# A change to a kernel

A Trainium2 kernel in raw Bass. Each change is traced through the code before it is run; then its result is given, and at the end why.

## The inputs

From the reference program:

~~~python
kernel_name = 'mk_adaln_d1_jaxref_r4_91c680'
~~~

The reference program's inputs, by name, type and shape:

~~~text
L0_attn_x: float32 [16, 512, 256]
L0_attn_Wq: float32 [512, 256]
L0_attn_Wkv_down: float32 [64, 256]
L0_attn_Wk_up: float32 [512, 64]
L0_attn_Wv_up: float32 [512, 64]
L0_attn_Wo: float32 [256, 512]
L0_ffn_Wr: float32 [256, 8]
L0_ffn_br: float32 [8]
L0_ffn_W1: float32 [8, 256, 1024]
L0_ffn_b1: float32 [8, 1024]
L0_ffn_W2: float32 [8, 1024, 256]
L0_ffn_b2: float32 [8, 256]
L0_ffn_gamma: float32 [256]
L0_ffn_beta: float32 [256]
L0_ffn_token_mask: int32 [4, 512]
L0_c: float32 [16, 256]
L0_wmod: float32 [256, 1536]
~~~

## The kernel

This version passes the check below. Parts that the changes do not touch are left out, as marked.

~~~python
import math
# ... lines 2 to 8 stand in the diff
NB, T, D = 16, 512, 256
H, R = 8, 64
KC = D // P
TC = T // P
NT = NB * T
NCH = NT // P
E, F = 8, 1024
CAP = -(-NT * 5 // (E * 4))
BLK = 256
SPARES = BLK
EPS = 1e-5
# ... lines 20 to 26 stand in the diff
class Stream:
    def __init__(self, sem, per, step, base):
        self.sem, self.per, self.step, self.base = sem, per, step, base
    def done(self, ins):
        ins.then_inc(self.sem, self.step)
    def wait(self, eng, b, k):
        value = b * (self.per * self.step) + (k + 1) * self.step + self.base
        if not isinstance(value, int) or value > self.base:
            eng.wait_ge(self.sem, value)
def start(eng, streams):
    for stream in streams:
        if stream.base:
            eng.sem_inc(stream.sem, stream.base)
# ... lines 40 to 43 left out
        self.sem, self.parity = sem, parity
    def done(self, ins):
        ins.then_inc(self.sem, 16)
    def wait(self, eng, b):
        eng.wait_ge(self.sem, b * 8 + (16 - 8 * self.parity))
class Chain:
    def __init__(self, eng, sem):
        self.eng, self.sem, self.n = eng, sem, 0
# ... lines 52 to 59 left out
def build_program(nc, ap, out):
    top = ExitStack()
    with top:
        def sb(name, shape, dt=F32, ctx=top):
            return ctx.enter_context(nc.sbuf_tensor(name, shape, dt))
        def sem(name, ctx=top):
            return ctx.enter_context(nc.semaphore(name))
        PS = top.enter_context(nc.psum_tensor("PS", [P, 8, 512], F32))
        h2_dram = nc.dram_tensor("h2_rows", [NT + SPARES, D + E], F32).ap()
        acc_dram = nc.dram_tensor("acc_rows", [NT + SPARES, D], F32).ap()
        mod_dram = nc.dram_tensor("mod_rows", [NB, 5, D], F32).ap()
        m = dict(PS=PS, h2_dram=h2_dram, acc_dram=acc_dram, mod_dram=mod_dram)
        m["X1"] = sb("X1", [P, NCH, D])
        m["IDENT"] = sb("IDENT", [P, P])
        m["LOGITS"] = sb("LOGITS", [P, NCH, E])
        m["SAME"], m["LOWER"] = sb("SAME", [P, P]), sb("LOWER", [P, P])
        for k, shape in (("RANK8", [P, E]), ("IOT", [P, P]), ("SPARE", [P, E * CAP // P]), ("TOK1", [P, 2, NCH]), ("ECOL", [P, 1]),
                         ("PIDX", [P, 1]), ("LOW8", [P, 1]), ("NEED", [P, BASE - 1]), ("NBLEV", [P, NBLV]),
                         ("LEVEL", [P, NDIG, BASE]), ("STEP", [P, NDIG, BASE]), ("MOVE", [P, NDIG, BASE])):
            m[k] = sb(k, shape)
        with ExitStack() as attn:
            def sba(name, shape, dt=F32):
                return sb(name, shape, dt, attn)
            for k, shape, dt in (
# ... lines 84 to 88 left out
                    ("SA", [P, KC, NB], F32), ("CA1", [P, KC, NB], F32),
                    ("K2", [P, 2, T], F32R), ("Q2", [P, H, T], F32R),
# ... lines 91 to 94 left out
        m["GBG"], m["s_gbg"] = sb("GBG", [P, NB, D]), sem("tgbg")
        m["INFO"], m["GATEp"] = sb("INFO", [1, 3 * E + 2], I32), sb("GATEp", [P, 7])
        m["s_w1"], m["s_w2"], m["s_b"] = Stream(sem("fw1"), 1, 16, 0), Stream(sem("fw2"), 1, 16, 0), sem("fb")
        with nc.Block() as block:
            with ExitStack() as kept:
                def sbk(name, shape, dt=F32):
                    return sb(name, shape, dt, kept)
                m["IDX"] = sbk("IDX", [P, E * CAP // P], U32)
# ... lines 103 to 111 left out
def attention(nc, ap, m, sem, sb):
    PS, IDENT, X1, LOGITS = m["PS"], m["IDENT"], m["X1"], m["LOGITS"]
    AH, AL, DH, DL, GH, GL, WR, BR = (m[k] for k in ("AH", "AL", "DH", "DL", "GH", "GL", "WR", "BR"))
    x_rows = ap["L0_attn_x"].rearrange("b (c p) n -> p (b c) n", p=P)
    NHI, NLO = sb("NHI", [P, KC, T], F32R), sb("NLO", [P, KC, T], F32R)
    MODB = sb("MODB", [P, 4, D])
    K1, K2 = sb("K1", [P, 2, T], F32R), m["K2"]
    V1, ONE = m["V1"], m["ONE"]
    Q1, Q2 = sb("Q1", [P, H, T], F32R), m["Q2"]
    NMAX, MROW = sb("NMAX", [P, 2, 2 * TC]), sb("MROW", [2 * TC, P], F32R)
    PF, SF = sb("PF", [P, 2 * TC, T]), sb("SF", [P, 2, 2, T])
    SPAN = (NB - 4) * TC * D
    def late(offset, *shape, rows=P):
        size = math.prod(shape)
        assert offset + size <= SPAN
        flat = X1[0:rows, 4 * TC:NCH, :].rearrange("p c n -> p (c n)")[:, offset:offset + size]
        if len(shape) == 2:
            return flat.rearrange("p (j n) -> p j n", j=shape[0])
        return flat
    WQ, WK, WD = late(0, H, D, rows=R), late(2048, H, R, rows=R), late(2560, D, rows=R)
    C, SG, ST = late(2816, D, rows=NB), late(3072, D, rows=NB), late(3328, KC, NB)
    DIFF, DIFM = late(3360, P).bitcast(I32), late(3488, P).bitcast(I32)
# ... lines 134 to 140 stand in the diff
    modt_ps = PS[:, 1, 0:4 * NB].rearrange("p (j b) -> p j b", j=4)
    wdt_ps = PS[:, 2, 0:KC * R].rearrange("p (k r) -> p k r", k=KC)
    def pair_ps(j):
        return PS[:, 3 * (j // 2), (j % 2) * D:(j % 2 + 1) * D]
    s_c, s_wmt, s_wa, s_wm, s_wo, s_gb, s_wr = (sem(x) for x in ("s_c", "s_wmt", "s_wa", "s_wm", "s_wo", "s_gb", "s_wr"))
    s_id, s_zero, s_const, s_keypad, s_pad, s_diff, s_mask = (sem(x) for x in ("s_id", "s_zero", "s_const", "s_keypad", "s_pad", "s_diff", "s_mask"))
# ... lines 147 to 151 left out
    XF, RDEN = sb("XF", [P, T]), sb("RDEN", [P, T // 32])
    XH, XL = sb("XH", [P, H // 2, T], F32R), sb("XL", [P, H // 2, T], F32R)
    XN1, H2 = sb("XN1", [P, TC, D]), sb("H2", [P, TC, D])
    LTF = sb("LTF", [P, T])
    YT = sb("YT", [P, 2, D])
    NF, H2T = sb("NF", [P, KC, T]), sb("H2T", [P, TC, KC, P])
# ... lines 158 to 162 left out
    def S(name, per, step=1, base=1):
        streams.append(Stream(sem(name), per, step, base))
# ... lines 165 to 180 left out
    s_mdma, m["s_h2out"] = S("mdma", H // 2, 16), S("h2out", 2, 16)
    s_h2out = m["s_h2out"]
    def st_bank(n):
        return PS[:, n % 2, :]
    def mx_bank(n):
        return PS[:, 2 + n % 2, :]
    def num_bank(p):
        return PS[:, 4 + p % 2, :]
# ... lines 189 to 218 left out
    def exists(b):
        return not isinstance(b, int) or 0 <= b < NB
    def job_bank(job):
        return PS[:, 6 + banks[job], :]
    def final(b):
        return isinstance(b, int) and b == NB - 1
    final_den, FINAL_PROJ = mx_bank(0), (0, 1, 3, 4)
    s_hmul2, s_hadd2 = sem("hmul2"), sem("hadd2")
    def proj_bank(b, job):
        return PS[:, FINAL_PROJ[job[1]], :] if final(b) else job_bank(job)
# ... lines 229 to 242 left out
    def batches(eng, body, first=3, looped=NB - 6):
# ... lines 244 to 249 left out
        for b in range(first + looped, NB + 2):
            body(b, b % 2)
    with nc.Block() as block:
        @block.sync
        def _(sp):
            def load_x(b, par, row):
                sp.dma_start(X1[:, bass.ds(row, TC), :], x_rows[:, bass.ds(row, TC), :]
                             ).then_inc(s_xin[par].sem, 16)
# ... lines 258 to 268 left out
            for j, name in enumerate(("L0_ffn_gamma", "L0_ffn_beta")):
                sp.dma_start(GB[:, j, :], ap[name].partition_broadcast(NB)).then_inc(s_gb, 16)
# ... lines 271 to 273 left out
            for row in range(NT, NT + SPARES, P):
                sp.dma_start(m["h2_dram"][row:row + P, :], ZERO).then_inc(s_out, 16)
                sp.dma_start(m["acc_dram"][row:row + P, :], ZERO[:, 0:D]).then_inc(s_out, 16)
            def body(b, par):
                if not (isinstance(b, int) and b == -2) and exists(b + 3):
                    row = snap(sp, (b + 3) * TC)
                    s_stat[0].wait(sp, b + 1, 2 * TC - 1)
                    load_x(b + 3, 1 - par, row)
                for n in range(UNITS):
# ... lines 283 to 297 left out
                    for _, pb in due((MOD_AT,), b, n):
                        row = snap(sp, pb)
                        s_gbb.wait(sp, pb - 1, TC - 1)
                        sp.dma_start(MODB[:, :, :], m["mod_dram"][bass.ds(row, 1), 0:4, :].rearrange("a j n -> (a j) n").partition_broadcast(P)
                                     ).then_inc(s_modin[(par - MOD_AT // UNITS) % 2].sem, 16)
            batches(sp, body)
        @block.gpsimd
        def _(pool):
            pool.memset(IDENT[:, :], 0.0).then_inc(s_id, 1)
            pool.wait_ge(s_id, 1)
            pool.affine_select(out=IDENT[:, :], in_=IDENT[:, :], compare_op=ALU.not_equal, fill=1.0, base=0,
                               pattern=[[-1, P]], channel_multiplier=1).then_inc(s_id, 1)
# ... lines 310 to 314 left out
            pool.iota(DIFF, pattern=[[1, P]], base=P, channel_multiplier=-1).then_inc(s_diff, 1)
# ... lines 316 to 318 left out
            def norm_scale(b):
# ... lines 320 to 322 left out
                cols, k, st = slice(0 if new else TC, 2 * TC if old else TC), scale_of(b), s_norm
                mean, var = MV[:, cols, 0], MV[:, cols, 1]
                v, y, t, nmr = (x[:, cols] for x in (NV, NY, NTMP, NB1))
                eps, half, one5, neg1 = (x[:, cols] for x in (EPSC, HALF, ONE5, NEG1))
# ... lines 327 to 363 left out
            def routing_constants():
                n = [0]
                def link(ins):
                    ins.then_inc(s_rc, 1)
                    n[0] += 1
                    pool.wait_ge(s_rc, n[0])
                f32 = dict(allow_small_or_imprecise_dtypes=True)
                RANK8, IOT, SPARE, TOK1, NEED, NBLEV = (m[x] for x in ("RANK8", "IOT", "SPARE", "TOK1", "NEED", "NBLEV"))
                LEVEL, STEP, MOVE = (m[x] for x in ("LEVEL", "STEP", "MOVE"))
                link(pool.iota(RANK8[:, :], pattern=[[-1, E]], base=E, channel_multiplier=0, **f32))
                link(pool.iota(ECOLI, pattern=[[0, 1]], base=0, channel_multiplier=1))
                link(pool.iota(m["PIDX"][:, :], pattern=[[0, 1]], base=0, channel_multiplier=1, **f32))
# ... lines 376 to 388 stand in the diff
                link(pool.tensor_tensor(COUNT, COUNT, SIGN, ALU.mult))
                link(pool.memset(MID2[:, :, 0:BY_DVE + 1], 0.0))
                for half in range(2):
                    link(pool.memset(MID2[:, half, BY_DVE + 1:], 0.5 * weight(NDIG // 2 * (half + 1) - 1)))
                link(pool.memset(NEED[:, 0:BY_DVE], float(CAP)))
                link(pool.memset(NEED[:, BY_DVE:], float(2 * CAP - NT)))
                for j, blocks in enumerate((0, 0, 2, 3, 4)):
                    link(pool.memset(NBLEV[:, j:j + 1], float(2 * blocks * BLK - NT)))
                for d in range(NDIG):
                    link(pool.tensor_scalar(STEP[:, d, :], SIGN, weight(d), None, ALU.mult))
                    link(pool.tensor_scalar(LEVEL[:, d, :], COUNT, weight(d), None, ALU.mult))
                for half in range(2):
                    rows = slice(NDIG // 2 * half, NDIG // 2 * (half + 1))
                    link(pool.tensor_tensor(LEVEL[:, rows, :], LEVEL[:, rows, :],
                                            MID2[:, half:half + 1, :].broadcast_to([P, NDIG // 2, BASE]), ALU.add))
# ... lines 404 to 407 left out
            def body(b, par):
                for n in range(UNITS):
# ... lines 410 to 420 left out
                    for job in [x for x in ORDER if x[0] == "n1t" and (at_slot(x) + LAG["n1t"]) % UNITS == n]:
                        idx, jb = job[1], b + job[2]
                        if exists(jb):
                            s_nhi.wait(pool, jb, idx)
                            s_q.wait(pool, jb - 1, 3)
                            s_nlo.done(pool.tensor_tensor(NLO[:, idx, :], NF[:, idx, :], NHI[:, idx, :].bitcast(F32),
                                                          ALU.subtract))
                    if n % 8 == (XH_AT + 1) % 8:
                        xb, p = unit(b, n - XH_AT - 1)
                        p = p // 8
                        if exists(xb) and not (final(xb) and p == H // 2 - 1):
                            s_xhi.wait(pool, xb, p)
                            s_proj.wait(pool, xb - 1, TC - 1)
                            s_xlo.done(pool.tensor_tensor(XL[:, p, :], XF[:, :], XH[:, p, :].bitcast(F32), ALU.subtract))
# ... lines 435 to 448 left out
            s_xn2.wait(pool, NB - 1, TC - 1)
            for c in range(TC):
                add_beta(NB - 1, c)
        @block.scalar
        def _(act):
# ... lines 454 to 456 left out
            for j in range(2):
                act.activation(DH[:, :, j * R:(j + 1) * R], wdt_ps, ACT.Copy).then_inc(s_aset, 1)
            act.activation(C[:, 0:1], C[:, 1:2], ACT.Exp)
            def body(b, par):
                for n in range(UNITS):
                    at = (b, n) if isinstance(b, int) else None
                    if at == (-1, 8):
                        act.wait_ge(s_pset, A_DONE)
                        for k in range(KC):
                            act.activation(AH[:, k, :], PS[:, 4 + k, :], ACT.Copy, scale=float(R) ** -0.5).then_inc(s_aset, 1)
                        act.wait_ge(s_dset, SA_DONE)
                    if at == (-1, 12):
                        act.wait_ge(s_pset, WOT_T)
                        for j in range(2):
                            act.activation(WOT[:, 2 * j:2 * j + 2, :], PS[:, 3 * j, :].rearrange("p (j n) -> p j n", j=2),
                                           ACT.Copy).then_inc(s_aset, 1)
                    if at == (-1, 13):
                        act.wait_ge(s_pset, G_DONE)
                        for j in range(2):
                            act.activation(GH[:, 2 * j:2 * j + 2, :], PS[:, 3 * j, :].rearrange("p (j n) -> p j n", j=2),
                                           ACT.Copy).then_inc(s_aset, 1)
                    if at == (-1, 26):
                        act.wait_ge(s_pset, MODS)
                        for j, raw in ((0, PS[0:NB, 1, 0:D]), (2, PS[0:NB, 1, D:2 * D]), (1, PS[0:NB, 0, 0:D]), (4, PS[0:NB, 0, D:2 * D])):
                            act.activation(MR[:, j, :], raw, ACT.Copy).then_inc(s_aset, 1)
# ... lines 482 to 486 left out
                    for job, odds in [(job, odds) for job in ORDER for odds, lag in ACTS.get(job[0], ()) if (at_slot(job) + lag) % UNITS == n]:
# ... lines 488 to 493 left out
                        jp = (par + off) % 2
                        if kind == "mrow":
                            s_mt.wait(act, jb, idx)
                            s_mdma.wait(act, jb, idx - 1)
                            s_mrow.done(act.activation(MROW[:, :], bank[0:2 * TC, 0:P], ACT.Copy))
                        elif kind == "q":
                            s_q.wait(act, jb, idx)
                            s_st.wait(act, jb - 1, 8 * idx + 7)
                            for odd in odds:
                                for half in range(2):
                                    s_qhi.done(act.activation(Q1[half * R:(half + 1) * R, 2 * idx + odd, :],
                                                              bank[odd * R:(odd + 1) * R, :], ACT.Copy))
                        elif kind == "lat":
                            s_lat.wait(act, jb, 0)
                            s_st.wait(act, jb - 2, UNITS - 1)
                            s_latc.done(act.activation(K1[0:R, jp, :], bank[0:R, :], ACT.Copy))
                            s_vt.wait(act, jb - 1, 0)
                            s_latc.done(act.activation(LTF[:, :], bank, ACT.Copy))
                            s_latc.wait(act, jb, 0)
                            s_latc.done(act.activation(K2[0:R, jp, :], K1[0:R, jp, :].bitcast(F32), ACT.Copy))
                        elif kind == "vt":
                            s_vt.wait(act, jb, 0)
                            s_pv.wait(act, jb - 2, TC * (H // 2) - 1)
                            s_v.done(act.activation(V1[:, jp, :, :],
                                                      bank.rearrange("p (c r) -> p c r", c=TC)[:, :, 0:R], ACT.Copy))
                        elif kind == "n1t":
                            s_n1t.wait(act, jb, idx)
                            s_nlo.wait(act, jb - 1, idx)
                            s_nf.done(act.activation(NF[:, idx, :], bank, ACT.Identity,
                                                     bias=m["SA"][:, idx, bass.ds(jb, 1)], scale=m["CA1"][:, idx, bass.ds(jb, 1)]))
# ... lines 524 to 541 left out
                    for c, pb in due(XN2_AT, b, n):
                        s_norm.wait(act, scale_of(pb + 1), NORM_OPS - 1)
                        s_h2out.wait(act, pb - 1, 1)
# ... lines 545 to 556 left out
        def _(dve):
# ... lines 558 to 642 left out
            def body(b, par):
                pb, pp, nb = b - 1, 1 - par, b + 2
                for n in range(UNITS):
# ... lines 646 to 719 left out
                    for c, nb in due([x - 2 * UNITS for x in STAT_AT], b, n) if at is None or b != -1 else [(c, 1) for c in range(TC) if n == 13]:
                        if c == 0:
                            s_xin[par].wait(dve, nb)
# ... lines 723 to 725 left out
        def _(pe):
# ... lines 727 to 770 left out
            def body(b, par):
                for n in range(UNITS):
# ... lines 773 to 800 left out
                    if exists(tb):
                        (p, odd, c), kp = split(u), (par + (n + 1) // UNITS) % 2
# ... lines 803 to 808 left out
                        keys = slice(c * P, (c + 1) * P)
# ... lines 810 to 812 left out
                    if exists(tb):
                        h, c, kp = u // TC, u % TC, (par + (n + AHEAD) // UNITS) % 2
# ... lines 815 to 819 left out
                    for job in JOBS.get(n, []):
# ... lines 821 to 826 left out
                        jp = (par + off) % 2
# ... lines 828 to 830 left out
                        elif kind == "q":
                            s_nhi.wait(pe, jb, KC - 1)
                            s_nlo.wait(pe, jb, KC - 1)
                            cols = slice(2 * idx * R, 2 * (idx + 1) * R)
                            for k in range(KC):
                                last = hi_lo_matmul(pe, bank, (AH[:, k, cols], AL[:, k, cols]),
# ... lines 837 to 877 left out
                    if n % 4 == PV_AT % 4:
                        tb, u = unit(b, n - PV_AT)
                        if exists(tb):
                            p, vp = u // 8, (par + (n - PV_AT) // UNITS) % 2
# ... lines 882 to 912 left out
def route(nc, ap, m, sem, sb, block):
    PS, IDENT, LOGITS = m["PS"], m["IDENT"], m["LOGITS"]
    NS = NCH // TC
    SLOTC = E * CAP // P
    RING = 8
    STEPS = 2 * NCH // RING
    FAR = 4.0 * NT
    EQ, OH1, OH2, L2 = (sb(x, [P, NCH, E]) for x in ("EQ", "OH1", "OH2", "L2"))
    KEY = sb("KEY", [P, TC, NS, E])
    M1, M2, I1, I2, EX, W1, W2, DEN = (sb(x, [P, NCH]) for x in ("M1", "M2", "I1", "I2", "EX", "W1", "W2", "DENr"))
    HI, LO, LOW, SGN, EQT, RANK, SEL, SCAN, DST, ZT = (
        sb(x, [P, T]) for x in ("HI", "LO", "LOW", "SGN", "EQT", "RANK", "SEL", "SCAN", "DST", "ZT"))
    SAME, LOWER, ONES, BEFORE = m["SAME"], m["LOWER"], sb("ONES", [P, P]), sb("BEFORE", [P, P])
    RANK8, IOT, SPARE, TOK1, ECOL, PIDX, LOW8 = (m[x] for x in ("RANK8", "IOT", "SPARE", "TOK1", "ECOL", "PIDX", "LOW8"))
    LEVEL, STEP, MOVE, NEED, NBLEV = (m[x] for x in ("LEVEL", "STEP", "MOVE", "NEED", "NBLEV"))
    CAND, CNTS, NEXTC = sb("CAND", [P, 2, BASE]), sb("CNTS", [P, BASE - 1]), sb("NEXTC", [P, BASE])
    PASS, DIG = sb("PASS", [P, BASE - 1]), sb("DIG", [P, 1])
# ... lines 930 to 971 stand in the diff
        pool.tensor_scalar(PICK[:, :], IOT[:, 0:E], PRIOR[:, 0:1], OVER[:, 0:1], ALU.is_equal, ALU.mult).then_inc(s_nbp, 1)
        pool.tensor_scalar(LASTB[:, :], BLOCKS[:, :], -1.0, None, ALU.add).then_inc(s_nbp, 1)
        pool.wait_ge(s_nbp, 3)
        for j, which in enumerate((PIDX, LASTB, FIRSTB)):
            pool.tensor_scalar(TABLE[:, j * E:(j + 1) * E], PICK[:, :], which[:, :], None, ALU.mult).then_inc(s_nbp, 1)
            pool.wait_ge(s_nbp, 4 + j)
        pool.tensor_scalar(TABLE[:, 3 * E:3 * E + 1], OVER[:, 0:1], 1.0, None, ALU.mult).then_inc(s_nbp, 1)
# ... lines 979 to 992 stand in the diff
        act.wait_ge(s_pool, POOL_CONSTS)
        act.activation(SGN[:, :], HI[:, :], ACT.Sign, bias=ONES[:, 0:1], accum_out=ASG[:, :]).then_inc(s_asg, 1)
        def blocks(d):
            if d == 1:
                act.wait_ge(s_nbt, 1)
                act.activation(TOTAL[:, :], asg_ps, ACT.Copy).then_inc(s_nba, 1)
            if d == 2:
                act.wait_ge(s_nbt, 2)
                act.activation(PRIOR[:, :], prior_ps, ACT.Copy, accum_out=FIRSTB[:, :]).then_inc(s_nba, 1)
                act.activation(JUNKB[:, :], OVER[:, :], ACT.Copy, accum_out=BLOCKS[:, :]).then_inc(s_nba, 1)
        for d in range(NDIG):
            if d % (NDIG // 2) == 0:
                act.wait_ge(s_split, 3 if d else 1)
            act.wait_ge(s_db, d + 1)
            for j in range(BY_DVE + 1, BASE):
                act.activation(JUNK[j - 1][:, :], (LOW if d >= NDIG // 2 else HI)[:, :], ACT.Sign, bias=CAND[:, d % 2, j:j + 1],
                               accum_out=CNTS[:, j - 1:j]).then_inc(s_cnta, 1)
# ... lines 1010 to 1022 stand in the diff
        sp.dma_start(m["B1R"][:, :], ap["L0_ffn_b1"].rearrange("e (f p) -> (e f) p", p=P)).then_inc(m["s_b"], 16)
        sp.dma_start(m["B2"][:, :, :], ap["L0_ffn_b2"].partition_broadcast(P)).then_inc(m["s_b"], 16)
        sp.dma_start(m["GBG"][:, :, :], m["mod_dram"][:, 4, :].partition_broadcast(P)).then_inc(m["s_gbg"], 16)
        sp.wait_ge(s_key, TC)
        rows = m["h2_dram"][0:NT, D:D + E].rearrange("(c q p) e -> q p c e", p=P, q=TC)
        for q in range(TC):
            sp.dma_start(rows[q], KEY[:, q, :, :]).then_inc(s_tab, 16)
        sp.wait_ge(s_info, 1)
# ... lines 1031 to 1037 left out
    def _(pe):
# ... lines 1039 to 1044 left out
        for d in range(NDIG):
            pe.wait_ge(s_cnt, BY_DVE * (d + 1))
            pe.wait_ge(s_cnta, (BASE - 1 - BY_DVE) * (d + 1))
            pe.matmul(cnt_ps, SAME[:, :], CNTS[:, :], start=True, stop=True).then_inc(s_sum, 1)
            if d == 1:
                pe.wait_ge(s_pool, BEFORE_AT)
# ... lines 1051 to 1057 left out
        pe.wait_ge(s_tot, 1)
        pe.matmul(tot_ps, SAME[:, :], CNT[:, 3:4], start=True, stop=True)
        pe.matmul(off_ps, LOWER[:, :], CNT[:, 2:3], start=True, stop=True).then_inc(s_sum, 1)
        pe.wait_ge(s_tot, 2)
        pe.matmul(off_ps, LOWER[:, :], CNT[:, 5:6], start=True, stop=True).then_inc(s_sum, 1)
        pe.wait_ge(s_tot, 3)
# ... lines 1064 to 1079 stand in the diff
        def link(ins):
            ins.then_inc(s_dve, 1)
            n[0] += 1
            dve.wait_ge(s_dve, n[0])
        rank8 = RANK8[:, :].unsqueeze(1).broadcast_to([P, NCH, E])
        link(dve.tensor_reduce(M1[:, :], LOGITS[:, :, :], AX.X, ALU.max))
        link(dve.tensor_tensor(EQ[:, :, :], LOGITS[:, :, :], by_expert(M1[:, :]), ALU.is_equal))
        link(dve.tensor_tensor(EQ[:, :, :], EQ[:, :, :], rank8, ALU.mult))
        link(dve.tensor_reduce(I1[:, :], EQ[:, :, :], AX.X, ALU.max))
        link(dve.tensor_tensor(OH1[:, :, :], rank8, by_expert(I1[:, :]), ALU.is_equal))
        link(dve.scalar_tensor_tensor(out=L2[:, :, :], in0=OH1[:, :, :], scalar=-3.0e38, in1=LOGITS[:, :, :],
                                      op0=ALU.mult, op1=ALU.add))
        link(dve.tensor_reduce(M2[:, :], L2[:, :, :], AX.X, ALU.max))
        link(dve.tensor_tensor(DEN[:, :], M2[:, :], M1[:, :], ALU.subtract))
        dve.sem_inc(s_dd, 1)
        link(dve.tensor_tensor(EQ[:, :, :], L2[:, :, :], by_expert(M2[:, :]), ALU.is_equal))
        link(dve.tensor_tensor(EQ[:, :, :], EQ[:, :, :], rank8, ALU.mult))
        link(dve.tensor_reduce(I2[:, :], EQ[:, :, :], AX.X, ALU.max))
        link(dve.tensor_tensor(OH2[:, :, :], rank8, by_expert(I2[:, :]), ALU.is_equal))
# ... lines 1099 to 1106 left out
        dve.wait_ge(s_pool, POOL_CONSTS)
# ... lines 1108 to 1111 left out
        m["s_h2out"].wait(dve, NB - 1, 1)
# ... lines 1113 to 1118 left out
        def digit(d):
            half, par, last = d // (NDIG // 2), d % 2, d % (NDIG // 2) == NDIG // 2 - 1
            dve.wait_ge(s_db, d + 1)
            for j in range(1, BY_DVE + 1):
                dve.tensor_scalar(JUNK[j - 1][:, :], (HI, LOW)[half][:, :], CAND[:, par, j:j + 1], None, ALU.is_ge, ALU.add,
                                  accum_out=CNTS[:, j - 1:j]).then_inc(s_cnt, 1)
            dve.tensor_tensor(NEXTC[:, :], CAND[:, par, :], MOVE[:, d, :], ALU.add).then_inc(s_ab, 1)
# ... lines 1126 to 1129 left out
            if d == 6:
                dve.wait_ge(s_nbt, 3)
                dve.tensor_copy(m["INFO"][:, :], table_ps[0:1, :]).then_inc(s_info, 1)
# ... lines 1133 to 1136 left out
            dve.scalar_tensor_tensor(out=CAND[:, 1 - par, :], in0=STEP[:, d, :], scalar=DIG[:, :], in1=NEXTC[:, :],
# ... lines 1138 to 1142 left out
        dve.scalar_tensor_tensor(out=LOW[:, :], in0=HI[:, :], scalar=CAND[:, NDIG // 2 % 2, 0:1], in1=LO[:, :], op0=ALU.subtract,
# ... lines 1144 to 1150 left out
        link(dve.tensor_scalar(EQT[:, :], LOW[:, :], thr, None, ALU.is_equal, ALU.add, accum_out=CNT[:, 2:3]))
# ... lines 1152 to 1155 left out
        link(dve.scalar_tensor_tensor(out=RANK[:, :], in0=SGN[:, :], scalar=FAR, in1=SCAN[:, :], op0=ALU.mult, op1=ALU.add))
        dve.wait_ge(s_sum, NDIG + 1)
        link(dve.tensor_scalar(CNT[:, 4:5], tot_ps, 0.5, float(CAP - NT // 2), ALU.mult, ALU.add))
        link(dve.tensor_tensor(CNT[:, 4:5], CNT[:, 4:5], off_ps, ALU.subtract))
# ... lines 1160 to 1164 left out
        link(dve.scalar_tensor_tensor(out=DST[:, :], in0=SCAN[:, :], scalar=CNT[:, 6:7], in1=SEL[:, :],
                                      op0=ALU.add, op1=ALU.mult))
# ... lines 1167 to 1169 left out
        def to_integers(j):
            link(dve.tensor_scalar(DI[:, j, :], D12[:, j, :], float(BIG), None, ALU.add))
# ... lines 1172 to 1174 left out
        def to_floats(j):
            dve.wait_ge(s_dv, 4 * j + 2)
            dve.tensor_copy(AF[:, j, :], AI[:, j, :]).then_inc(s_dv, 1)
            dve.tensor_copy(BF[:, j, :], BI[:, j, :]).then_inc(s_dv, 1)
            dve.wait_ge(s_dv, 4 * j + 4)
        def second(j):
            if j == 0:
                link(dve.tensor_tensor(EQ[:, :, :], by_tok, by_expert(D12[:, 0, :]), ALU.is_equal))
            elif j == 1:
                link(dve.scalar_tensor_tensor(out=EQ[:, :, :], in0=EQ[:, :, :], scalar=float(BIG), in1=by_tok,
# ... lines 1185 to 1189 left out
            elif j == 4:
                to_places(1)
            elif j == 5:
                to_floats(1)
        link(dve.tensor_reduce(D12[:, 0, :], by_tok, AX.X, ALU.min))
# ... lines 1195 to 1215 stand in the diff
        streams.append(Stream(sem(name), per, step, base))
        return streams[-1]
    FC, BT = F // P, BLK // P
    x = {}
    for k, per in (("w1h", 2), ("w2h", 1), ("w1l", 2), ("w2l", 1)):
# ... lines 1221 to 1223 left out
    x["gx"], x["sc"], x["tok"] = S("fgx", 1, 16 * BT, 0), S("fsc", BT, 16, 0), S("ftok", 4)
# ... lines 1225 to 1227 left out
    m["xs"], m["xstreams"], m["s_init"], m["s_idx"] = x, streams, sem("finit"), sem("fidx")
# ... lines 1229 to 1233 left out
def half_of_inner(j):
    return slice(j * (F // 2), (j + 1) * (F // 2))
def high_weights_1(act, m, a):
    m["s_w1"].wait(act, a, 0)
    for j in range(2):
        cols = half_of_inner(j)
        m["xs"]["w1h"].done(act.activation(m["W1H"][:, :, cols], m["W1F"][:, :, cols], ACT.Copy))
def high_weights_2(act, m, a):
    m["s_w2"].wait(act, a, 0)
    m["xs"]["w2h"].done(act.activation(m["W2H"][:, :, :], m["W2F"][:, :, :], ACT.Copy))
def low_weights_1(dve, m, a, j):
    cols = half_of_inner(j)
    m["xs"]["w1h"].wait(dve, a, j)
    m["xs"]["w1l"].done(dve.tensor_tensor(m["W1L"][:, :, cols], m["W1F"][:, :, cols], m["W1H"][:, :, cols].bitcast(F32), ALU.subtract))
# ... lines 1248 to 1252 left out
def first_scatter(pool, m):
    start(pool, m["xstreams"])
    s_init = m["s_init"]
    for k in ("TOKP", "TOKG", "TOKS", "TOKN"):
        pool.iota(m[k][:, :].bitcast(I32), pattern=[[P, BLK // P]], base=NT, channel_multiplier=1).then_inc(s_init, 1)
    pool.memset(m["YS"][:, :, :], 0.0).then_inc(s_init, 1)
    pool.memset(m["GATEp"][:, :], 0.0).then_inc(s_init, 1)
    pool.memset(m["NOUGHT"][:, :], 0).then_inc(s_init, 1)
    pool.wait_ge(s_init, 7)
    scatter(pool, m)
def experts(nc, ap, m, sem, sb, block):
    PS, IDENT, IDX, INFO = m["PS"], m["IDENT"], m["IDX"], m["INFO"]
# ... lines 1265 to 1278 left out
    s_w1h, s_w2h, s_w1l, s_w2l, s_gx, s_sc, s_tok = (m["xs"][x] for x in ("w1h", "w2h", "w1l", "w2l", "gx", "sc", "tok"))
# ... lines 1280 to 1282 left out
    xt_bank = PS[:, 0, :]
    xt = xt_bank.rearrange("p (k n) -> p k n", k=KC)
    def h_bank(f):
        return PS[:, 1 + f % 4, 0:BLK]
    def y_bank(t):
        return PS[:, 5 + t, 0:D]
# ... lines 1289 to 1313 left out
    def _(pool):
# ... lines 1315 to 1324 left out
        def block(e, a, g, k):
# ... lines 1326 to 1329 left out
            s_tok.done(pool.tensor_copy(TOKN[:, :], IDX[:, bass.ds(e * (CAP // P) + k * BT, BT)]))
# ... lines 1331 to 1340 left out
        m["s_h2out"].wait(pool, NB - 1, 1)
        def first(e, a, g):
            pool.wait_ge(m["s_idx"], 1)
        each(pool, first, block, block)
        total = pool.value_load(INFO[0:1, 3 * E + 1:3 * E + 2], min_val=2, max_val=E * MAXB)
        for late in range(2):
            g = total + late
# ... lines 1348 to 1355 left out
    def _(act):
# ... lines 1357 to 1363 left out
        act.activation(B1[:, :], xt_bank[:, 0:E * FC], ACT.Copy).then_inc(s_b1, 1)
# ... lines 1365 to 1422 left out
    def _(pe):
# ... lines 1424 to 1430 left out
        def mm1(g, f):
            s_gelu.wait(pe, g, f - 4)
            cols = slice(f * P, (f + 1) * P)
# ... lines 1434 to 1471 left out
def last_norm(nc, out, m, sem, sb, block):
    X1, PS, GBG, s_gbg = m["X1"], m["PS"], m["GBG"], m["s_gbg"]
    GROUPS = (2, 4, 4, 4, 2)
    FIRST = [sum(GROUPS[:j]) * TC for j in range(len(GROUPS) + 1)]
    STEPS, VAR_DONE, PAIRS, BANKS = 10, 6, NCH // 2, 8
    A = sb("A", [P, NCH, D])
    S6 = sb("S6", [P, NCH, 6])
    VAR, DEL, SUM, Y, TMP, NMR = (sb(x, [P, NCH]) for x in ("VAR", "DELt", "SUMt", "Yr", "TMP", "NMR"))
    GATE, HALF = sb("GATEt", [P, NB]), sb("HALFt", [P, NCH])
    s_half = sem("thalf")
    s_in, s_first = [sem(f"tin{b}") for b in range(NB)], [sem(f"tfirst{c}") for c in range(TC)]
# ... lines 1483 to 1490 left out
    def _(sp):
# ... lines 1492 to 1502 left out
        sp.wait_ge(s_out, 16 * NB)
    @block.vector
    def _(dve):
# ... lines 1506 to 1513 left out
        def step(j, k):
            cols = slice(FIRST[j], FIRST[j + 1])
# ... lines 1516 to 1520 left out
            elif k == 1:
                dve.tensor_tensor(d, mean_e, mean_o, ALU.subtract).then_inc(s_step, 1)
            elif k == 2:
                dve.wait_ge(s_step, STEPS * j + 1)
                dve.scalar_tensor_tensor(out=v, in0=m2_o, scalar=1.0 / D, in1=t, op0=ALU.mult, op1=ALU.add).then_inc(s_step, 1)
            elif k == 3:
                dve.wait_ge(s_step, STEPS * j + 3)
# ... lines 1528 to 1530 left out
            elif k == 5:
                dve.wait_ge(s_step, STEPS * j + 4)
# ... lines 1533 to 1536 left out
            elif k == 7:
                dve.wait_ge(s_step, STEPS * j + 7)
                dve.scalar_tensor_tensor(out=t, in0=t, scalar=-0.5, in1=v, op0=ALU.mult, op1=ALU.mult).then_inc(s_step, 1)
            elif k == 8:
                dve.wait_ge(s_step, STEPS * j + 8)
                dve.scalar_tensor_tensor(out=y, in0=t, scalar=1.5, in1=y, op0=ALU.add, op1=ALU.mult).then_inc(s_step, 1)
            elif k == 9:
                dve.wait_ge(s_step, STEPS * j + 9)
                dve.scalar_tensor_tensor(out=nmr, in0=s, scalar=-0.5, in1=y, op0=ALU.mult, op1=ALU.mult).then_inc(s_step, 1)
        def scale(q):
            dve.wait_ge(s_xn, 2 * q + 2)
            dve.tensor_tensor(A[:, 2 * q:2 * q + 2, :], pair_bank(q).rearrange("p (c n) -> p c n", c=2),
                              GBG[:, 2 * q // TC:2 * q // TC + 1, :].broadcast_to([P, 2, D]), ALU.mult).then_inc(s_mul, 1)
        dve.wait_ge(s_gbg, 16)
        for j in range(len(GROUPS) + 2):
# ... lines 1552 to 1555 left out
            early, late = slots * 3 // 8, slots - slots * 11 // 16
# ... lines 1557 to 1572 left out
    def _(act):
        for j in range(len(GROUPS)):
            act.wait_ge(s_step, STEPS * (j + 1))
            for c in range(FIRST[j], FIRST[j + 1]):
                if c % 2 == 0 and c // 2 >= BANKS:
                    act.wait_ge(s_mul, c // 2 - BANKS + 1)
                act.activation(pair_bank(c // 2)[:, c % 2 * D:(c % 2 + 1) * D], A[:, c, :], ACT.Identity,
                               scale=Y[:, c:c + 1], bias=NMR[:, c:c + 1]).then_inc(s_xn, 1)
    @block.gpsimd
    def _(pool):
        pool.memset(HALF[:, :], -0.5).then_inc(s_half, 1)
        pool.wait_ge(s_half, 1)
        def power(j):
            cols = slice(FIRST[j], FIRST[j + 1])
            pool.wait_ge(s_step, STEPS * j + VAR_DONE)
            pool.tensor_tensor(Y[:, cols], VAR[:, cols], HALF[:, cols], ALU.pow).then_inc(s_pow, 1)
# ... lines 1589 to 1609 left out
~~~

## The check

Each version is built for the chip and then run in the instruction-level simulator with its race detector on. The run must end, and the outputs must be finite and agree with the reference within bounds. A version can fail by a data race, a semaphore race, a deadlock, NaN or inf, wrong values, a read of memory that it has not written, or a refusal by the build. The simulator fills memory that was never written with NaN and refuses most reads of bytes that still belong to an earlier tile.

## Change 1, to the kernel above

~~~diff
--- before.py
+++ after.py
@@ -2,7 +2,7 @@
 from contextlib import ExitStack
 import concourse.bass as bass
 from concourse import mybir
-F32, F32R = mybir.dt.float32, mybir.dt.float32r
+F32, F32R, F16 = mybir.dt.float32, mybir.dt.float32r, mybir.dt.float16
 U32, I32 = mybir.dt.uint32, mybir.dt.int32
 ALU, ACT, AX = mybir.AluOpType, mybir.ActivationFunctionType, mybir.AxisListType
 P = 128
@@ -20,7 +20,7 @@
 UNITS = H * TC
 BIG = 127 * P
 NDIG, HALF_BITS, BASE, BY_DVE = 10, 15, 8, 4
-MID, AT_MID = NT // 2, 3.0 * NT / 4
+QUART = NT // 4
 NBLV = CAP // BLK
 def weight(d):
     return float(BASE ** (NDIG // 2 - 1 - d % (NDIG // 2)) << (HALF_BITS if d < NDIG // 2 else 0))
@@ -134,7 +134,7 @@
     WM, WO, WV = late(3616, KC, 6 * D), late(6688, KC, H * R), late(7712, H // 2, R)
     WOT, GB, MR = late(8224, H // 2, D), late(9248, 2, D, rows=NB), late(9760, 5, D, rows=NB)
     MA = late(11040, 2, D, rows=NB)
-    ZTOK, SIGN, COUNT, MID2 = late(11552, 2 * NCH), late(11680, BASE), late(11688, BASE), late(11696, 2, BASE)
+    SIGN, COUNT, MID2 = late(11680, BASE), late(11688, BASE), late(11696, 2, BASE)
     ECOLI = late(11712, 1).bitcast(I32)
     ZERO = MODB[:, :, :].rearrange("p j n -> p (j n)")[:, 0:D + E]
     silu_ps = PS[:, 0, 0:KC * NB].rearrange("p (k b) -> p k b", k=KC)
@@ -376,13 +376,11 @@
                 link(pool.tensor_scalar(m["LOW8"][:, :], m["PIDX"][:, :], float(E), None, ALU.is_lt))
                 link(pool.iota(IOT[:, :], pattern=[[1, P]], base=0, channel_multiplier=0, **f32))
                 link(pool.iota(SPARE[:, :].rearrange("p (k t) -> p k t", t=SPARES // P), pattern=[[0, E * CAP // SPARES], [P, SPARES // P]],
-                               base=NT + 1 - MID, channel_multiplier=1, **f32))
+                               base=NT, channel_multiplier=1, **f32))
                 for j in range(2):
-                    link(pool.iota(TOK1[:, j, :].rearrange("p (a b) -> p a b", a=TC), pattern=[[P, TC], [TC * P, NCH // TC]], base=1 - MID,
-                                   channel_multiplier=1, **f32))
-                tok = TOK1[:, :, :].rearrange("p j n -> p (j n)")
-                link(pool.tensor_scalar(ZTOK, tok, 0.0, AT_MID, ALU.is_equal, ALU.mult))
-                link(pool.tensor_tensor(tok, tok, ZTOK, ALU.add))
+                    for k in range(4):
+                        link(pool.iota(TOK1[:, j, :].rearrange("p (a k b) -> p k a b", a=TC, k=4)[:, k, :, :], pattern=[[P, TC], [TC * P, NB // 4]],
+                                       base=1 if k % 2 else -QUART, channel_multiplier=1, **f32))
                 link(pool.memset(SIGN[:, 0:BY_DVE + 1], 1.0))
                 link(pool.memset(SIGN[:, BY_DVE + 1:], -1.0))
                 link(pool.iota(COUNT, pattern=[[1, BASE]], base=0, channel_multiplier=0, **f32))
@@ -930,42 +928,48 @@
     CNT, SUMS = sb("CNT", [P, 8]), sb("SUMS", [P, 2])
     D12 = sb("D12", [P, 2, NCH])
     DI, AI, BI = (sb(x, [P, 2, NCH], U32) for x in ("DI", "AI", "BI"))
-    AF, BF = sb("AF", [P, 2, NCH]), sb("BF", [P, 2, NCH])
+    AF, BF = sb("AF", [P, 2, NCH], F16), sb("BF", [P, 2, NCH], F16)
     with ExitStack() as digits:
         BITS = digits.enter_context(nc.sbuf_tensor("BITS", [P, 2, T], U32))
         JUNK = [digits.enter_context(nc.sbuf_tensor(f"JUNK{j}", [P, T], F32)) for j in range(BASE - 1)]
-    OB, OE, OA = sb("OB", [P, 2, RING, P], F32R), sb("OE", [P, 2, RING, SLOTC]), sb("OA", [P, 2, RING, SLOTC], F32R)
-    RPOOL = 5
-    ZP = sb("ZP", [P, P])
-    LF, LM = sb("LF", [P, SLOTC]), sb("LM", [P, SLOTC])
+    OB, OE, OA = (sb(x, [P, 2, w, RING], F16) for x, w in (("OB", P), ("OE", SLOTC), ("OA", SLOTC)))
+    NUMB, TOK16 = sb("NUMB", [P, P, RING], F16), sb("TOK16", [P, 2 * NCH], F16)
+    sb("SPACE", [P, 3 * T])
+    ZP = sb("ZP", [P, P], F16)
+    LW, LP, LBASE = sb("LW", [P, 2, SLOTC]), sb("LP", [P, 2, SLOTC]), sb("LBASE", [P, 2, SLOTC])
     ASG, TOTAL, OVER, PRIOR, FIRSTB, BLOCKS, LASTB = (
         sb(x, [P, w]) for x, w in (("ASG", 1), ("TOTAL", 1), ("OVER", NBLV), ("PRIOR", NBLV), ("FIRSTB", 1), ("BLOCKS", 1), ("LASTB", 1)))
     JUNKB, PICK, TABLE = sb("JUNKB", [P, NBLV]), sb("PICK", [P, E]), sb("TABLE", [P, 3 * E + 2])
     s_pool, s_dve, s_exp, s_key, s_tab = (sem(x) for x in ("s_rpool", "s_rdve", "s_rexp", "s_rkey", "s_rtab"))
     s_kt, s_sum, s_cnt, s_tot, s_dt = (sem(x) for x in ("s_rkt", "s_rsum", "s_rcnt", "s_rtot", "s_rdt"))
-    s_ob, s_oa, s_oe, s_oact, s_mm, s_list, s_dd = (sem(x) for x in ("s_rob", "s_roa", "s_roe", "s_roact", "s_rmm", "s_rlist", "s_rdd"))
+    s_ob, s_oa, s_oe, s_mm, s_list = (sem(x) for x in ("s_rob", "s_roa", "s_roe", "s_rmm", "s_rlist"))
+    s_dd = sem("s_rdd")
     s_cnta, s_split, s_db, s_ab, s_info, s_sgn = (sem(x) for x in ("s_rcnta", "s_rsplit", "s_rdb", "s_rab", "s_rinfo", "s_rsgn"))
     s_asg, s_nbp, s_nba, s_nbt, s_iot, s_dv = (sem(x) for x in ("s_rasg", "s_rnbp", "s_rnba", "s_rnbt", "s_riot", "s_rdv"))
-    ZEROS, BEFORE_AT, POOL_CONSTS = 3, 5, 5
+    ZEROS, BEFORE_AT, POOL_CONSTS = 3, 5, 7
     m["s_tab"] = s_tab
     kt_ps = PS[:, 0, :]
     cnt_ps, off_ps, tot_ps = PS[:, 1, 0:BASE - 1], PS[:, 2, 0:1], PS[:, 3, 0:1]
     dt_ps = PS[:, 4, :]
-    list_ps, iot_ps = PS[:, 5, 0:SLOTC], PS[:, 7, 0:P]
+    lists = PS[:, 5:8:2, 0:SLOTC]
+    list_ps = [PS[:, 5 + 2 * h, 0:SLOTC] for h in range(2)]
     asg_ps, prior_ps, table_ps = PS[:, 6, 0:1], PS[:, 6, 8:8 + NBLV], PS[:, 6, 16:16 + 3 * E + 2]
-    af, bf, tok = (x[:, :, :].rearrange("p j n -> p (j n)") for x in (AF, BF, TOK1))
+    af, bf = (x[:, :, :].rearrange("p j n -> p (j n)") for x in (AF, BF))
     def by_expert(x):
         return x.unsqueeze(2).broadcast_to([P, NCH, E])
     @block.gpsimd
     def _(pool):
         pool.memset(ONES[:, :], 1.0).then_inc(s_pool, 1)
         pool.memset(ZT[:, :], 0.0).then_inc(s_pool, 1)
+        m["s_h2out"].wait(pool, NB - 1, 1)
         pool.memset(ZP[:, :], 0.0).then_inc(s_pool, 1)
         pool.wait_ge(s_pool, ZEROS)
         pool.memset(BEFORE[:, :], 1.0).then_inc(s_pool, 1)
         pool.wait_ge(s_pool, ZEROS + 1)
         pool.affine_select(out=BEFORE[:, :], in_=BEFORE[:, :], compare_op=ALU.is_gt, fill=0.0, base=0,
                            pattern=[[1, P]], channel_multiplier=-1).then_inc(s_pool, 1)
+        for h in range(2):
+            pool.tensor_scalar(LBASE[:, h, :], SPARE[:, :], -1.0, float(QUART * (1 + 2 * h)), ALU.mult, ALU.add).then_inc(s_pool, 1)
         pool.wait_ge(s_nba, 1)
         pool.tensor_scalar(OVER[:, :], NBLEV[:, :], TOTAL[:, :], LOW8[:, :], ALU.is_lt, ALU.mult).then_inc(s_nbp, 1)
         pool.wait_ge(s_nba, 3)
@@ -979,14 +983,9 @@
         pool.wait_ge(s_nbp, 7)
         pool.tensor_scalar(TABLE[:, 3 * E + 1:3 * E + 2], BLOCKS[:, :], 1.0, None, ALU.mult).then_inc(s_nbp, 1)
         first_scatter(pool, m)
-        for j in range(STEPS):
-            pool.wait_ge(s_oe, j + 1)
-            pool.tensor_tensor(OA[:, j % 2, 0:RPOOL, :], OE[:, j % 2, 0:RPOOL, :],
-                               tok[:, j * RING:j * RING + RPOOL].unsqueeze(2).broadcast_to([P, RPOOL, SLOTC]),
-                               ALU.mult).then_inc(s_oa, 1)
+        pool.wait_ge(s_info, 1)
     @block.scalar
     def _(act):
-        act.activation(iot_ps, IOT[:, :], ACT.Copy).then_inc(s_iot, 1)
         act.wait_ge(s_dd, 1)
         act.activation(EX[:, :], DEN[:, :], ACT.Exp).then_inc(s_exp, 1)
         act.wait_ge(s_split, 1)
@@ -1010,13 +1009,12 @@
             blocks(d)
         act.wait_ge(s_ab, 2 * NDIG + 2)
         act.activation(SGN[:, :], LOW[:, :], ACT.Sign, bias=CAND[:, NDIG % 2, 0:1], scale=-1.0, accum_out=CNT[:, 1:2]).then_inc(s_sgn, 1)
+        m["s_h2out"].wait(act, NB - 1, 1)
+        act.activation(NUMB[:, :, :], IOT[:, :].unsqueeze(2).broadcast_to([P, P, RING]), ACT.Copy).then_inc(s_iot, 1)
+        act.activation(TOK16[:, :], TOK1[:, :, :].rearrange("p j n -> p (j n)"), ACT.Copy).then_inc(s_iot, 1)
         high_weights_1(act, m, 0)
         high_weights_2(act, m, 0)
-        for j in range(STEPS):
-            act.wait_ge(s_oe, j + 1)
-            for r in range(RPOOL, RING):
-                act.activation(OA[:, j % 2, r, :], OE[:, j % 2, r, :], ACT.Copy,
-                               scale=tok[:, j * RING + r:j * RING + r + 1]).then_inc(s_oact, 1)
+        act.wait_ge(s_info, 1)
         m["s_h2out"].wait(act, NB - 1, 1)
     @block.sync
     def _(sp):
@@ -1064,16 +1062,17 @@
         for q in range(TC):
             last = pe.transpose(dt_ps[:, q * P:(q + 1) * P], DST[:, q * P:(q + 1) * P], IDENT[:, :])
         last.then_inc(s_dt, 1)
-        for par in range(2):
-            pe.matmul(list_ps, ZP[:, :], ZP[:, 0:SLOTC], start=(par == 0), stop=False).then_inc(s_mm, 1)
+        for h in range(2):
+            pe.matmul(list_ps[h], ZP[:, :], ZP[:, 0:SLOTC], start=True, stop=False).then_inc(s_mm, 1)
         for j in range(STEPS):
             pe.wait_ge(s_ob, j + 1)
             pe.wait_ge(s_oa, j + 1)
-            pe.wait_ge(s_oact, (RING - RPOOL) * (j + 1))
             for r in range(RING):
-                last = pe.matmul(list_ps, OB[:, j % 2, r, :], OA[:, j % 2, r, :], start=False, stop=False)
+                last = pe.matmul(list_ps[j % 2], OB[:, j % 2, :, r], OA[:, j % 2, :, r], start=False, stop=False)
             last.then_inc(s_mm, 1)
-        pe.matmul(list_ps, ZP[:, :], ZP[:, 0:SLOTC], start=False, stop=True).then_inc(s_list, 1)
+        for h in range(2):
+            last = pe.matmul(list_ps[h], ZP[:, :], ZP[:, 0:SLOTC], start=False, stop=True)
+        last.then_inc(s_list, 1)
     @block.vector
     def _(dve):
         n = [0]
@@ -1195,21 +1194,26 @@
         to_integers(0)
         to_places(0)
         to_floats(0)
-        dve.wait_ge(s_iot, 1)
+        dve.wait_ge(s_iot, 2)
         for j in range(STEPS):
+            cols = slice(j * RING, (j + 1) * RING)
             dve.wait_ge(s_mm, j + 1)
-            dve.tensor_tensor(OE[:, j % 2, :, :], iot_ps[:, 0:SLOTC].unsqueeze(1).broadcast_to([P, RING, SLOTC]),
-                              af[:, j * RING:(j + 1) * RING].unsqueeze(2).broadcast_to([P, RING, SLOTC]), ALU.is_equal).then_inc(s_oe, 1)
-            dve.tensor_tensor(OB[:, j % 2, :, :], iot_ps.unsqueeze(1).broadcast_to([P, RING, P]),
-                              bf[:, j * RING:(j + 1) * RING].unsqueeze(2).broadcast_to([P, RING, P]), ALU.is_equal).then_inc(s_ob, 1)
+            dve.tensor_tensor(OE[:, j % 2, :, :], NUMB[:, 0:SLOTC, :], af[:, cols].unsqueeze(1).broadcast_to([P, SLOTC, RING]),
+                              ALU.is_equal).then_inc(s_oe, 1)
+            dve.tensor_tensor(OB[:, j % 2, :, :], NUMB[:, :, :], bf[:, cols].unsqueeze(1).broadcast_to([P, P, RING]),
+                              ALU.is_equal).then_inc(s_ob, 1)
+            dve.wait_ge(s_oe, j + 1)
+            dve.tensor_tensor(OA[:, j % 2, :, :], OE[:, j % 2, :, :], TOK16[:, cols].unsqueeze(1).broadcast_to([P, SLOTC, RING]),
+                              ALU.mult).then_inc(s_oa, 1)
             second(j)
         low_weights_1(dve, m, 0, 0)
         dve.wait_ge(s_list, 1)
-        link(dve.scalar_tensor_tensor(out=LF[:, :], in0=list_ps, scalar=0.0, in1=SPARE[:, :], op0=ALU.is_equal, op1=ALU.mult))
-        link(dve.tensor_scalar(LM[:, :], list_ps, AT_MID, -AT_MID, ALU.is_equal, ALU.mult))
-        link(dve.tensor_tensor(LF[:, :], LF[:, :], LM[:, :], ALU.add))
-        dve.scalar_tensor_tensor(out=m["IDX"][:, :], in0=list_ps, scalar=float(MID - 1), in1=LF[:, :], op0=ALU.add,
-                                 op1=ALU.add).then_inc(m["s_idx"], 1)
+        dve.tensor_scalar(LW[:, :, :], lists, 0.0, None, ALU.is_gt)
+        link(dve.scalar_tensor_tensor(out=LP[:, :, :], in0=lists, scalar=0.0, in1=LBASE[:, :, :], op0=ALU.not_equal, op1=ALU.mult))
+        link(dve.tensor_tensor(LP[:, :, :], LP[:, :, :], LW[:, :, :], ALU.subtract))
+        link(dve.tensor_tensor(LP[:, :, :], lists, LP[:, :, :], ALU.add))
+        link(dve.tensor_tensor(LP[:, 0, :], LP[:, 0, :], LP[:, 1, :], ALU.add))
+        dve.tensor_tensor(m["IDX"][:, :], LP[:, 0, :], SPARE[:, :], ALU.add).then_inc(m["s_idx"], 1)
 def expert_tiles(m, sem, sb):
     streams = []
     def S(name, per, step=1, base=1):
~~~

### Trace

**Step 1. The diff in order.**
- An F16 dtype is added, and `MID`/`AT_MID` become `QUART = NT // 4` = 2048.
- `ZTOK` goes from `late`. SPARE gets base NT, and TOK1 is filled by eight iotas.
- AF and BF become F16. OB, OE and OA become F16 with RING innermost.
- NUMB, TOK16 and `SPACE` are new. ZP is F16, LF/LM become LW/LP/LBASE, and `s_oact` goes.
- `POOL_CONSTS` is 7. There are two lists, in PSUM banks 5 and 7, and `iot_ps` goes.
- Pool waits on h2out before ZP and builds LBASE. The OA loops leave Pool and ScalarE, which now wait on `s_info` in their place.
- ScalarE writes NUMB and TOK16. PE seeds two lists and accumulates into `list_ps[j % 2]`.
- VectorE makes OE, OB and OA, then decodes with LW and LP.

**Step 2. Token code.** Column a*16 + k*4 + b has true token 2048k + 512b + 128a + p. With r the remainder in 0..2047, odd k stores r+1 (1..2048) and even k stores r-2048 (-2048..-1). Every value is nonzero and exact in fp16. The view `"p (a k b) -> p k a b"` with k fixed is [P,4,4], which matches `[[P, TC], [TC * P, NB // 4]]`.

**Step 3. Does parity pick the right list?** Step j takes columns 8j..8j+7. Step 0 covers a=0, k=0,1; step 1 covers k=2,3; step 8 starts the second choice at column 64 with k=0,1 again; step 15 has k=2,3. So h = j % 2 holds k = 2h and 2h+1.

**Step 4. Decoding.** A negative v in list h gives v + 2048(1+2h) = 4096h + r, which is right. A positive v subtracts LW = 1 and gives 2048(2h+1) + r, also right. LBASE subtracts SPARE and the last line adds it back, so an empty slot yields SPARE = NT and up. The arithmetic closes if both lists begin at zero and take only the one-hot products.

**Step 5. Semaphores.** `s_pool` counts ONES, ZT, ZP (3), BEFORE twice (5), LBASE twice (7), which equals `POOL_CONSTS = 7`. `s_mm` has two seeds plus one per step. VectorE's step j waits `j + 1`: step 0 passes on seed 0, step 1 on seed 1, and step 2 needs 3, which is step 0's matmuls, so OB/OA slot 0 is free. Step 15 needs 16, which is step 13. PE waits `s_ob` and `s_oa` at j+1. `s_iot` reaches 2 through NUMB and TOK16. No wait on `s_oact` remains in the printed lines.

**Step 6. New operands.** OB stationary `OB[:, j % 2, :, r]` is [128,128] fp16 with a step of 8 elements, and the moving operand is [128,80]. Both have their partitions in dim 0, and the output is fp32 in one bank. No VectorE decode instruction takes more than one PSUM input, `lists`, within the Trainium skill's PSUM rule of at most one PSUM tensor input. LW has no increment of its own, but LP follows it on the same strict FIFO and the subtraction waits on LP's increment.

**Step 7. Where do the new buffers lie?** BITS and JUNK are opened in `with ExitStack() as digits:` and released before OB is allocated, so the following tensors take over their bytes. The sizes per partition:
- BITS is 2*512*4 = 4096, and JUNK is 7*2048 = 14336, ending at 18432.
- CAP = 1280, so SLOTC = 80. The old OB + OE + OA were 8192 + 5120 + 5120 = 18432, exactly the same, so the old ZP began just past JUNK6.
- The new OB is 0..4096, OE ..6656, OA ..9216, NUMB ..11264, TOK16 ..11520, and SPACE (3*512*4 = 6144) ..17664.
- ZP is then 17664..17920, LW ..18560, LP ..19200, LBASE ..19840.

JUNK6 covers 16384..18432. The pad is 768 bytes short, so ZP lies wholly inside JUNK6, at its fp32 columns 320..383. LBASE starts at 19200 and is clear.

**Step 8. Is JUNK6 written after ZP's memset and before its read?** Pool runs `pool.memset(ZP[:, :], 0.0)` once, at the start. ScalarE waits `act.wait_ge(s_pool, POOL_CONSTS)`, then for every digit runs `for j in range(BY_DVE + 1, BASE)`, j = 5, 6, 7, writing `JUNK[j - 1][:, :]`. At j=7 that is JUNK6 in full, ten times. PE reads ZP only after all its digit waits, in `pe.matmul(list_ps[h], ZP[:, :], ZP[:, 0:SLOTC], start=True, stop=False)`. No second memset of ZP is in the printed lines.

**Step 9. Is it a race?** Pool's memset precedes ScalarE's writes through `s_pool`. The writes precede PE's read through `pe.wait_ge(s_cnta, (BASE - 1 - BY_DVE) * (d + 1))`. Everything is ordered, so the race detector has nothing to report here.

**Step 10. What does ZP hold?** Sign writes fp32 +1, -1 or 0. Read as fp16, +1.0 (0x3F800000) gives halves 0 and 1.875, and -1.0 gives 0 and -1.875. Both are finite. For odd row i and odd column j, ZP.T @ ZP adds a sum of 128 terms of about ±3.5, up to about 450. It is added at the seed and again at the closing `start=False, stop=True` matmul, so up to about 900 enters both lists.

**Step 11. Consequence.** In those slots both lists become nonzero, so LBASE is applied twice and v is shifted by hundreds. IDX then names wrong tokens, or spare slots turn into real rows. Some indices may fall below zero before the U32 conversion, where a bounds refusal is possible. The experts then gather and scatter the wrong rows.

**Step 12. Other aliases.** OE/OA/NUMB/TOK16 over JUNK0..3: VectorE writes OE/OA after its own digits, and ScalarE writes NUMB/TOK16 after `s_ab` reaches 2*NDIG + 2, past the last digit. LW and LP are written late. ASG now follows Pool's h2out wait through `s_pool`. These close.

**Step 13. Weighing.** The semaphores, the code and the decode hold. The certain fault is the overwritten ZP, which the `SPACE` pad fails to clear. It is ordered and finite, so corrupted routing and wrong outputs are forecast, with an out-of-range index as the nearest alternative. The residual doubt is whether the allocator places tensors in this stacked order, which the exact 18432 fit of the old buffers supports.

Verdict before the run: it gives wrong values (chance of passing: 20 in 100).

### Result

The version read memory that it had not written, or went out of bounds.

~~~text
RuntimeError: Attempt to read data for sbuf tensor ZP (id: 138) accessed memory that's potentially conflicting with
  - JUNK6 (line 934, 
~~~

## Trying a fix

Steps 7 and 8 already found this: the message's `ZP` sits at bytes 17664..17920, inside `JUNK6` at 16384..18432 (`line 934` belongs to `JUNK6`). ScalarE's digit writes took those bytes after the memset. `ZP` needs bytes outside `digits`, so it is allocated before them.

~~~diff
--- before.py
+++ after.py
@@ -930,4 +930,5 @@
     DI, AI, BI = (sb(x, [P, 2, NCH], U32) for x in ("DI", "AI", "BI"))
     AF, BF = sb("AF", [P, 2, NCH], F16), sb("BF", [P, 2, NCH], F16)
+    ZP = sb("ZP", [P, P], F16)
     with ExitStack() as digits:
         BITS = digits.enter_context(nc.sbuf_tensor("BITS", [P, 2, T], U32))
@@ -936,5 +937,4 @@
     NUMB, TOK16 = sb("NUMB", [P, P, RING], F16), sb("TOK16", [P, 2 * NCH], F16)
     sb("SPACE", [P, 3 * T])
-    ZP = sb("ZP", [P, P], F16)
     LW, LP, LBASE = sb("LW", [P, 2, SLOTC]), sb("LP", [P, 2, SLOTC]), sb("LBASE", [P, 2, SLOTC])
     ASG, TOTAL, OVER, PRIOR, FIRSTB, BLOCKS, LASTB = (
~~~

`ZP` takes 0..256, `JUNK6` now ends at 18688, and `LBASE` still starts at 19200, so both early constants stay clear. The total does not grow. `LW` and `LP` lie over `JUNK6` but are written after the lists. The memset follows Pool's h2out wait, which should cover its new place. The risk left is an attention tensor under `ZP`, or a second fault in the fp16 lists or decode that the first one hid. Chance of passing: 80 in 100.

The patched version failed with a semaphore race.

~~~text
SemaphoreRace: DVE (I-11143) waits for semaphore $171 fw1h >= 2, which can be met by Pool (I-10490) (incremented it to 1), Activation (I-10582) (incremented it to 2) and also by Activation (I-10582) (incremented it to 2), Activation (I-10583) (incremented it to 3): on hardware the wait may pass after either.
~~~

### A second try, on top of the first

The `ZP` fault is gone; a second one that it hid now shows. In `low_weights_1(dve, m, 0, 0)` VectorE waits for fw1h >= 2: base 1 from Pool's `start`, plus the first `high_weights_1` increment. Without Pool's unit, ScalarE's two increments (I-10582, I-10583) meet it too. Before the change, Pool's OA loop followed `first_scatter`, so PE's `s_oa` wait and VectorE's `s_mm` waits put `start` before this wait. The change moved OA to VectorE, and Pool's `start` now follows all its `s_nbp` increments with nothing waiting on it. The repair has to order all base increments of `xstreams` before the other engines use them. `start` placed before Pool's first `s_pool` increment does so: ScalarE and VectorE wait for `POOL_CONSTS`, PE for `BEFORE_AT`. A new semaphore would need a wait of its own.

~~~diff
--- before.py
+++ after.py
@@ -960,4 +960,5 @@
     @block.gpsimd
     def _(pool):
+        start(pool, m["xstreams"])
         pool.memset(ONES[:, :], 1.0).then_inc(s_pool, 1)
         pool.memset(ZT[:, :], 0.0).then_inc(s_pool, 1)
@@ -1256,5 +1257,4 @@
                                                    compute_op=ALU.add))
 def first_scatter(pool, m):
-    start(pool, m["xstreams"])
     s_init = m["s_init"]
     for k in ("TOKP", "TOKG", "TOKS", "TOKN"):
~~~

All seven `s_pool` increments now follow `start`, so fw1h holds 1 before ScalarE's first increment, and 2 can only mean the first half of W1H. The other `xstreams` gain the same order, and no count or byte changes. The risk is another ordering that the old `s_oa` chain gave, such as the memsets of `first_scatter` against later users of `YS` or `GATEp`, or a wrong value not yet reached. The streams of scatter and gather likely cover those. Chance of passing: 75 in 100.

The patched version passed the check.

The pass, in the simulator and not on a chip, confirms both repairs together; neither was passed alone. The last patch cures the semaphore race without taking back any of the change. Its order makes the `s_pool` constants follow the base increments, a small loss of freedom. The try's "has to order all base increments" goes further than the report, which concerns only Pool's base increment of fw1h and VectorE's wait. A new semaphore with a wait on VectorE alone would give that one order; whether other waits on `xstreams` would then race rests on left-out lines.

## Why change 1 failed

For `ZP` the rule is the check's own: most reads of bytes that still belong to an earlier tile are refused, and the read of `ZP` was. Before the change the exact fit of `OB`, `OE` and `OA` kept `ZP` clear. A chip would be harmed too (not run): the code orders the clear before the overwrite, so both lists would take nonzero sums instead of zeros.

The second rule is that of a wait for at least a count. An increment that the wait did not count is safe when it is ordered after the wait, or after the increments that the wait counted. ScalarE's second increment was ordered after neither, because Pool's base increment had no order against it. The old `OA` loop on Pool put the base increment before VectorE's wait. At this one wait ScalarE's first increment is among those counted either way, so the first half of `W1H` was written; the fault there is an ambiguous count.

The trace in hindsight. Steps 7 and 8 hold. The false turn for the outcome is in steps 10, 11 and 13. Step 9 asked about races on `ZP`, and step 10 then assumed that the simulator would hand PE the Sign values, so step 13 forecast wrong values. The section on the check had already warned of it: the simulator "refuses most reads of bytes that still belong to an earlier tile". The run likely stops at `pe.matmul(list_ps[h], ZP[:, :], ZP[:, 0:SLOTC], start=True, stop=False)`, before any list is decoded, so the index of step 11 was not reached. The message also supports the stacked placement that step 13 doubted.

Step 13's claim that the semaphores hold went further than step 5 had checked. Step 5 counted the semaphores of the lists but did not ask what else the removed Pool loop had ordered. That loop stood after `first_scatter`, so its increments also told the other engines that `start(pool, m["xstreams"])` had run. The first try cleared the `ZP` fault and met this missing order as a semaphore race. The patched version restores it by placing `start` before the first `s_pool` increment.

To carry over. When a change shrinks tensors that reuse released bytes, add up where each later tensor lands, and for one initialised early check that no write through the released tensor follows. When a change takes a loop off an engine, list what its waits and increments ordered besides their own data, base increments of semaphores included, and supply again whatever part of that order a remaining wait or access still needs.
